# A change to a kernel

A Trainium2 kernel in raw Bass. Each change is traced through the code before it is run; then its result is given, and at the end why.

## The inputs

From the reference program:

~~~python
kernel_name = 'mk_seq_preln_d2_jaxref_r8_07f0ae'
~~~

The reference program's inputs, by name, type and shape:

~~~text
L0_attn_x: float32 [1, 2048, 256]
L0_attn_mu_x: float32 [256]
L0_attn_Wx1: float32 [256, 320]
L0_attn_Wx2: float32 [256, 5, 64]
L0_attn_x_bias: float32 [5, 256]
L0_attn_Wr: float32 [256, 128]
L0_attn_Wk: float32 [256, 128]
L0_attn_Wv: float32 [256, 128]
L0_attn_Ww_a: float32 [256, 64]
L0_attn_Ww_b: float32 [64, 128]
L0_attn_bw: float32 [128]
L0_attn_Wg_a: float32 [256, 64]
L0_attn_Wg_b: float32 [64, 128]
L0_attn_bg: float32 [128]
L0_attn_bonus: float32 [16, 8]
L0_attn_ln_w: float32 [8]
L0_attn_ln_b: float32 [8]
L0_attn_Wo: float32 [128, 256]
L0_ffn_Wr: float32 [256, 8]
L0_ffn_br: float32 [8]
L0_ffn_W1: float32 [256, 1024]
L0_ffn_b1: float32 [1024]
L0_ffn_W2: float32 [1024, 256]
L0_ffn_b2: float32 [256]
L0_ffn_A1: float32 [8, 16, 256]
L0_ffn_B1: float32 [8, 1024, 16]
L0_ffn_A2: float32 [8, 16, 1024]
L0_ffn_B2: float32 [8, 256, 16]
L1_attn_wq_codes: float32 [256, 2048]
L1_attn_wq_scales: float32 [8, 2048]
L1_attn_bq: float32 [2048]
L1_attn_wk_codes: float32 [256, 2048]
L1_attn_wk_scales: float32 [8, 2048]
L1_attn_bk: float32 [2048]
L1_attn_wv_codes: float32 [256, 2048]
L1_attn_wv_scales: float32 [8, 2048]
L1_attn_bv: float32 [2048]
L1_attn_wo_codes: float32 [2048, 256]
L1_attn_wo_scales: float32 [64, 256]
L1_attn_bo: float32 [256]
L1_ffn_router_w: float32 [8, 256]
L1_ffn_gate_up_proj: float32 [8, 256, 1024]
L1_ffn_down_proj: float32 [8, 512, 256]
L1_ffn_shared_gate_w: float32 [256, 512]
L1_ffn_shared_up_w: float32 [256, 512]
L1_ffn_shared_down_w: float32 [512, 256]
~~~

## The kernel

This version passes the check below. Parts that the changes do not touch are left out, as marked.

~~~python
import concourse.bass as bass
from concourse import mybir
from contextlib import ExitStack
F32 = mybir.dt.float32
F32R = mybir.dt.float32r
ALU = mybir.AluOpType
ACT = mybir.ActivationFunctionType
AX = mybir.AxisListType
P = 128
T = 2048
D = 256
NT = T // P
# ... lines 13 to 26 left out
        self.before = 0
# ... lines 28 to 96 left out
def time_mix(nc, w, x_tok, ident, ln):
    with ExitStack() as ctx:
# ... lines 99 to 134 left out
        with ExitStack() as inner:
# ... lines 136 to 235 left out
            with nc.Block() as block:
# ... lines 237 to 392 left out
                def _(act):
# ... lines 394 to 398 left out
                    def projected(b, n):
                        act.wait_ge(proj_psum_ready, b * NM + n + 1)
                        if b >= 2:
# ... lines 402 to 404 left out
                            elif n == 2:
                                act.wait_ge(kv_ready, (b - 1) * V)
                                act.wait_ge(rk_ready, b - 1)
                            elif n == 3:
# ... lines 409 to 412 left out
                        elif n == 3:
# ... lines 414 to 727 left out
def lora_ffn(nc, w, x_tok, ident, ln):
# ... lines 729 to 732 left out
    NQ = 4 * E
    with ExitStack() as ctx:
# ... lines 735 to 756 left out
        with ExitStack() as stage:
# ... lines 758 to 763 left out
            weigh = st("lf_weigh", [NQ, 2, P])
            with ExitStack() as inner:
# ... lines 766 to 770 left out
                loads = (
# ... lines 772 to 775 left out
                    (weigh[:], w["c_weigh"]),
# ... lines 777 to 794 left out
            with ExitStack() as inner:
# ... lines 796 to 828 left out
                with nc.Block() as block:
# ... lines 830 to 839 left out
                    def _(pe):
# ... lines 841 to 864 left out
                        for b in range(NB):
                            tok = bass.ts(b, BT)
                            pe.wait_ge(chosen_copied, 2 * b + 2)
                            for k in range(5):
# ... lines 869 to 880 left out
                                else:
                                    last = nc.tensor.matmul(out, weigh[:, k - 3, :], chosenT[:, tok], start=True, stop=True)
# ... lines 883 to 988 left out
                        def first(f):
                            if f >= 4:
                                pe.wait_ge(h_ready, b * 2 * NF + 2 * (f - 4) + 2)
                            for c in range(NC):
                                three(nc, psum_h[:, f % 4, :], w1_hi[:, c, bass.ts(f, P)], w1_lo[:, c, bass.ts(f, P)],
                                      x_hi[:, c, tok], x_lo[:, c, tok], start=(c == 0), stop=False)
                            three(nc, psum_h[:, f % 4, :], b1t_hi[:, bass.ts(f, P)], b1t_lo[:, bass.ts(f, P)],
                                  low_hi[:, 0, tok], low_lo[:, 0, tok], start=False).then_inc(h_psum, 1)
                        def second(f):
                            pe.wait_ge(h_ready, b * 2 * NF + 2 * f + 1)
                            three(nc, psum_h[:, f % 4, :], b1t_hi[:, bass.ts(f, P)], b1t_lo[:, bass.ts(f, P)],
                                  low_hi[:, 1, tok], low_lo[:, 1, tok], start=False,
                                  skip_group_check=True).then_inc(h_psum, 1)
                        def down_rank(f):
                            pe.wait_ge(weighed, b * 2 * NF + 2 * f + 2)
                            for j in range(2):
                                last = nc.tensor.matmul(psum_t2[:, j, :], a2t[:, f, :], hidden[:, j, f, :],
                                                        start=(f == 0), stop=(f == NF - 1))
                            return last
                        first(0)
                        for f in range(NF):
                            if f + 1 < NF:
                                first(f + 1)
                            second(f)
                            if f >= 2:
                                down_rank(f - 2)
                        down_rank(NF - 2)
                        down_rank(NF - 1).then_inc(t2_psum, 1)
                        for i in range(TPB):
                            if i >= 2:
                                pe.wait_ge(added, b * TPB + i - 1)
                            for f in range(NF):
                                if i == 0:
                                    pe.wait_ge(mixed, b * NF + f + 1)
                                nc.tensor.matmul(psum_d[:, i % 2, 0:D], mix[:, f, bass.ts(i, P)], w2[:, f, :],
                                                 start=(f == 0), stop=False)
                            if i == 0:
                                pe.wait_ge(t2_steps, b * 3 + 3)
                            nc.tensor.matmul(psum_d[:, i % 2, 0:D], t2[:, 0, bass.ts(i, P)], b2t[:],
                                             start=False, stop=True).then_inc(d_psum, 1)
                        pe.wait_ge(added, b * TPB + TPB)
                @block.scalar
                def _(act):
                    with act.Fori(0, NB) as b:
                        def gelu(n, f, j):
                            act.wait_ge(h_psum, b * 2 * NF + n + 1)
                            nc.scalar.activation(hidden[:, j, f, :], psum_h[:, f % 4, :], ACT.Gelu_apprx_tanh,
                                                 bias=b1[:, f:f + 1]).then_inc(h_ready, 1)
                        for f in range(NF):
                            gelu(0 if f == 0 else 2 * f - 1, f, 0)
                            gelu(2 * f + 2 if f + 1 < NF else 2 * NF - 1, f, 1)
                @block.vector
                def _(dve):
                    with dve.Fori(0, NB) as b:
                        tok = bass.ts(b, BT)
                        for f in range(NF):
                            for j in range(2):
                                dve.wait_ge(h_ready, b * 2 * NF + 2 * f + j + 1)
                                nc.vector.tensor_tensor(hidden[:, j, f, :], hidden[:, j, f, :], weights[:, j, tok],
                                                        ALU.mult).then_inc(weighed, 1)
                            dve.wait_ge(weighed, b * 2 * NF + 2 * f + 2)
                            nc.vector.tensor_tensor(mix[:, f, :], hidden[:, 0, f, :], hidden[:, 1, f, :],
                                                    ALU.add).then_inc(mixed, 1)
                        dve.wait_ge(t2_psum, b + 1)
                        for j in range(2):
                            nc.vector.scalar_tensor_tensor(t2[:, j, :], psum_t2[:, j, :], SCALING, hits[:, j, tok],
                                                           ALU.mult, ALU.mult).then_inc(t2_steps, 1)
                        dve.wait_ge(t2_steps, b * 3 + 2)
                        nc.vector.tensor_tensor(t2[:, 0, :], t2[:, 0, :], t2[:, 1, :], ALU.add).then_inc(t2_steps, 1)
                        dve.wait_ge(biased, b * TPB + TPB)
                        for i in range(TPB):
                            row = x_tok[:, bass.ds(b * TPB + i, 1), :].rearrange("p a d -> p (a d)")
                            dve.wait_ge(d_psum, b * TPB + i + 1)
                            nc.vector.tensor_tensor(row, psum_d[:, i % 2, 0:D], row, ALU.add).then_inc(added, 1)
def attention(nc, w, x_tok, ident, ln):
    NH, HD = 16, 128
    SCALE = 1.0 / float(HD) ** 0.5
    BLK = 32
    NSC = P // BLK
    KT = T // P
# ... lines 1069 to 1075 stand in the diff
    plain_at = {kt: n for n, kt in enumerate(kt for kt in range(KT) if kt not in split_at)}
    V_JOBS = ((0,), (1,), (2,), (3, 4), (5,), (6,), (7,))
    def values(s):
        if 2 <= s < 6:
            return 0, (2 * s - 4, 2 * s - 3)
        g, t = divmod(s - PV - (2 * NB - 1) * CH, 2 * NB * CH)
        return g + 1, V_JOBS[t] if 0 <= g < NH // 2 - 1 and t < len(V_JOBS) else ()
    N_W = 16 * (1 + NSC)
    jobs = {}
    def job(key):
        jobs[key] = len(jobs)
    job(("q", 0, 0))
    job(("k", 0, 0))
    for s in range(STEPS):
        u, c = divmod(s, CH)
        if c == 0 and 1 <= u <= U:
            job(("turn", u - 1))
        if c == 1 and u + 1 < U:
            job(("q", *divmod(u + 1, NB)))
        if s < 3:
            job(("k", 0, s + 1))
        if u % NB == NB - 1 and u < U - 1:
            job(("k", u // NB + 1, c))
        if c == 2 and 2 <= u < U + 2:
            job(("sum", u - 2))
        if c == 3 and 2 <= u < U + 2:
            job(("out", u - 2, 0))
        if c == 0 and 3 <= u < U + 3:
            job(("out", u - 3, 1))
        g, pairs = values(s)
        for n in pairs:
            job(("v", g, n))
    with ExitStack() as ctx:
        def alloc(name, shape, dt=F32):
            return ctx.enter_context(nc.sbuf_tensor(name, shape, dt))
        def semaphore(name):
            return ctx.enter_context(nc.semaphore(name))
        x_hi = alloc("at_x_hi", [P, NC, T], F32R)
        x_lo = alloc("at_x_lo", [P, NC, T], F32R)
        cols = alloc("at_cols", [P, 3, NH])
        bo = alloc("at_bo", [P, D])
        codes, scales = alloc("at_codes", [P, 2, NC, HD]), alloc("at_scales", [P, 2, NC, HD])
        w_hi, w_lo = alloc("at_w_hi", [P, 2, NC, HD], F32R), alloc("at_w_lo", [P, 2, NC, HD], F32R)
        v_codes, v_scales = alloc("at_v_codes", [P, NC, 2 * HD]), alloc("at_v_scales", [P, NC, 2 * HD])
        wv_hi, wv_lo = alloc("at_wv_hi", [P, NC, 2 * HD], F32R), alloc("at_wv_lo", [P, NC, 2 * HD], F32R)
        bv = alloc("at_bv", [P, 2 * HD])
        o_codes, o_scales = alloc("at_o_codes", [P, D]), alloc("at_o_scales", [P, D])
        wo_hi, wo_lo = alloc("at_wo_hi", [P, D], F32R), alloc("at_wo_lo", [P, D], F32R)
        qk_loaded = [semaphore(f"at_{m}_loaded") for m in "qk"]
        v_loaded = semaphore("at_v_loaded")
        o_loaded = semaphore("at_o_loaded")
        w_split = [semaphore(f"at_w{m}_split") for m in "qk"]
        wv_split = semaphore("at_wv_split")
        wo_split = semaphore("at_wo_split")
        bv_loaded = semaphore("at_bv_loaded")
        bo_added = semaphore("at_bo_added")
        w_ready = semaphore("at_w_ready")
        w_free = semaphore("at_w_free")
        hi_ready = semaphore("at_hi_ready")
        def load_qk(sp, m, h):
            name, sem, col = "qk"[m], qk_loaded[m], slice(h * HD, (h + 1) * HD)
            sp.dma_start(codes[:, m], w[f"at_w{name}_codes"].rearrange("(c p) n -> p c n", p=P)[:, :, col]
                         ).then_inc(sem, 16)
            sc = w[f"at_w{name}_scales"].rearrange("(c q) n -> q c n", q=NSC)
            for q in range(NSC):
                sp.dma_start(scales[q * BLK:(q + 1) * BLK, m],
                             sc[q][:, col].partition_broadcast(BLK)).then_inc(sem, 16)
        def load_v(sp, g):
            col = slice(g * 2 * HD, (g + 1) * 2 * HD)
            sp.dma_start(v_codes[:], w["at_wv_codes"].rearrange("(c p) n -> p c n", p=P)[:, :, col]
                         ).then_inc(v_loaded, 16)
            sc = w["at_wv_scales"].rearrange("(c q) n -> q c n", q=NSC)
            for q in range(NSC):
                sp.dma_start(v_scales[q * BLK:(q + 1) * BLK],
                             sc[q][:, col].partition_broadcast(BLK)).then_inc(v_loaded, 16)
        def load_bv(sp, g):
            sp.dma_start(bv[:], w["at_bv"][0, g * 2 * HD:(g + 1) * 2 * HD].partition_broadcast(P)).then_inc(bv_loaded, 16)
        def load_o(sp, h):
            sp.dma_start(o_codes[:], w["at_wo_codes"][h * HD:(h + 1) * HD, :]).then_inc(o_loaded, 16)
            for q in range(NSC):
                sp.dma_start(o_scales[q * BLK:(q + 1) * BLK],
                             w["at_wo_scales"][h * NSC + q, :].partition_broadcast(BLK)).then_inc(o_loaded, 16)
        def split(pool, hi, whole, scale, lo, steps, n, part):
            if part == 0:
                nc.gpsimd.tensor_tensor(hi, whole, scale, ALU.mult).then_inc(steps, 1)
            elif part == 1:
# ... lines 1162 to 1207 left out
        with ExitStack() as inner:
# ... lines 1209 to 1216 left out
            v_whole = sb("at_v_whole", [P, max(PAIRED), 2 * HD])
            p_hi, p_lo = (sb(f"at_p_{part}", [P, 2, max(PAIRED), BT], F32R) for part in ("hi", "lo"))
# ... lines 1219 to 1239 left out
            inverted = semaphore("at_inverted")
            p_hi_ready = semaphore("at_p_hi_ready")
            p_lo_ready = semaphore("at_p_lo_ready")
            v_steps = semaphore("at_v_steps")
            pv_done = semaphore("at_pv_done")
            oT_hi_ready = semaphore("at_oT_hi_ready")
            oT_lo_ready = semaphore("at_oT_lo_ready")
            paired_jobs = [n for n in range(KT // 2) if 2 * n in split_at]
            halves = {key: n for n, key in enumerate(k for k in jobs if k[0] in "qk")}
            def pair(u, c, half):
                return prob[u % 2][:, c * KPC + 2 * half:c * KPC + 2 * half + 2, :]
            def bank(key):
                return psum_w[:, jobs[key] % 2, :]
            with nc.Block() as block:
                @block.sync
                def _(sp):
                    for h in range(NH):
                        if h + 1 < NH:
                            sp.wait_ge(w_split[1], (h + 1) * 3)
                            load_qk(sp, 1, h + 1)
                        if h % 2 == 0 and h // 2 + 1 < NH // 2:
                            sp.wait_ge(wv_split, (h // 2 + 1) * 3)
                            load_v(sp, h // 2 + 1)
                        if h >= 1:
                            sp.wait_ge(wo_split, h * 3)
                            load_o(sp, h)
                        if h + 1 < NH:
                            sp.wait_ge(w_split[0], (h + 1) * 3)
                            load_qk(sp, 0, h + 1)
                        if h % 2 == 0 and h // 2 + 1 < NH // 2:
                            sp.wait_ge(w_free, jobs["v", h // 2, KT // 2 - 1] + 1)
                            load_bv(sp, h // 2 + 1)
                @block.tensor
                def _(pe):
                    def claim(key):
                        if jobs[key] >= 2:
                            pe.wait_ge(w_free, jobs[key] - 1)
                    def project(m, h, b):
                        key = ("qk"[m], h, b)
                        claim(key)
                        pe.wait_ge(w_split[m], h * 3 + 3)
                        for c in range(NC):
                            last = three(nc, bank(key), w_hi[:, m, c, :], w_lo[:, m, c, :],
                                         x_hi[:, c, bass.ts(b, BT)], x_lo[:, c, bass.ts(b, BT)],
                                         start=(c == 0), stop=(c == NC - 1))
                        last.then_inc(w_ready, 1)
                    def project_v(g, n):
                        key = ("v", g, n)
                        claim(key)
                        pe.wait_ge(wv_split, g * 3 + 3)
                        for j in range(2):
                            i = n * 2 + j
                            for c in range(NC):
                                last = three(nc, bank(key)[:, bass.ts(j, 2 * HD)], x_hi[:, c, bass.ts(i, P)],
                                             x_lo[:, c, bass.ts(i, P)], wv_hi[:, c, :], wv_lo[:, c, :],
                                             start=(c == 0), stop=(c == NC - 1))
                        last.then_inc(w_ready, 1)
                    def score(u, c):
                        h, b = divmod(u, NB)
                        pe.wait_ge(w_free, jobs["q", h, b] + 1)
                        pe.wait_ge(w_free, jobs["k", h, c] + 1)
                        for t in range(KPC):
                            if t % 2 == 0 and u + c > 0:
                                pe.wait_ge(maxed, 2 * (u * CH + c - 1) + t // 2 + 1)
                            kt = c * KPC + t
                            last = three(nc, psum_s[:, t, :], k_hi[:, bass.ts(kt, P)], k_lo[:, bass.ts(kt, P)],
                                         q_hi[:, bass.ts(u % 2, BT)], q_lo[:, bass.ts(u % 2, BT)])
                            if t % 2 == 1:
                                last.then_inc(scored, 1)
                    def turn_top(u):
                        key = ("turn", u)
                        claim(key)
                        pe.wait_ge(top_ready, u + 1)
                        for t in range(TPB):
                            last = nc.tensor.transpose(bank(key)[:, bass.ts(t, P)], top[:, bass.ts(t, P)], ident[:])
                        last.then_inc(w_ready, 1)
                    def spread_top(u):
                        pe.wait_ge(w_free, jobs["turn", u] + 1)
                        if u >= 1:
                            pe.wait_ge(shifted, 2 * CH * u)
# ... lines 1320 to 1326 stand in the diff
                            pe.wait_ge(oT_lo_ready, u)
                        half = bass.ts(u // NB % 2, HD)
# ... lines 1329 to 1334 stand in the diff
                        slot = (u * CH + c) % 2
                        for t in range(PAIRED[c]):
                            kt = c * KPC + t
                            last = three(nc, psum_o[:], v_hi[:, split_at[kt], half], v_lo[:, split_at[kt], half],
                                         p_hi[:, slot, t, :], p_lo[:, slot, t, :],
                                         start=False, stop=(c == CH - 1 and t == PAIRED[c] - 1))
                        last.then_inc(pv_done, 1)
                    def sum_rows(u):
                        key = ("sum", u)
                        claim(key)
                        pe.wait_ge(sum_ready, u + 1)
                        for t in range(TPB):
                            last = nc.tensor.transpose(bank(key)[:, bass.ts(t, P)], acc[:, bass.ts(t, P)], ident[:])
                        last.then_inc(w_ready, 1)
                    def project_out(u, half):
                        key = ("out", u, half)
                        claim(key)
                        pe.wait_ge(oT_lo_ready, u + 1)
                        pe.wait_ge(wo_split, u // NB * 3 + 3)
                        for j in range(2):
                            tile = bass.ts(half * 2 + j, P)
                            last = three(nc, bank(key)[:, bass.ts(j, D)], oT_hi[:, tile], oT_lo[:, tile],
                                         wo_hi[:], wo_lo[:])
                        last.then_inc(w_ready, 1)
                    project(0, 0, 0)
                    project(1, 0, 0)
                    for s in range(STEPS):
                        u, c = divmod(s, CH)
                        pu, pc = divmod(s - PV, CH)
                        if u < U:
                            score(u, c)
                        if c == 0 and 1 <= u <= U:
                            turn_top(u - 1)
                        if c == 1 and u + 1 < U:
                            project(0, *divmod(u + 1, NB))
                        if s < 3:
                            project(1, 0, s + 1)
                        if u % NB == NB - 1 and u < U - 1:
# ... lines 1373 to 1387 stand in the diff
                def _(act):
                    def project_hi(m, h, b):
                        key = ("qk"[m], h, b)
                        act.wait_ge(w_ready, jobs[key] + 1)
                        nc.scalar.activation((q_hi, k_hi)[m][:, bass.ts(b % 2 if m == 0 else b, BT)], bank(key), ACT.Identity,
                                             bias=cols[:, m, h:h + 1]).then_inc(hi_ready, 1)
                    def keep(u, c, half):
                        n = 2 * (u * CH + c) + half
                        if u >= 2 and half == 0:
                            act.wait_ge(pv_done, (u - 2) * CH + c + 1)
                            act.wait_ge(summed, ((u - 2) * CH + c + 1) * 2)
                        act.wait_ge(scored, n + 1)
                        nc.scalar.activation(pair(u, c, half), psum_s[:, 2 * half:2 * half + 2, :],
                                             ACT.Copy).then_inc(kept, 1)
                    def exp(u, c, half):
                        act.wait_ge(shifted, 2 * (u * CH + c) + half + 1)
                        part = pair(u, c, half)
                        nc.scalar.activation(part, part, ACT.Exp, scale=SCALE).then_inc(exp_done, 1)
                    def split_hi(u, c):
                        n = u * CH + c
                        act.wait_ge(exp_done, 2 * n + 1)
                        if n >= 2:
                            act.wait_ge(pv_done, n - 1)
                        nc.scalar.activation(p_hi[:, n % 2, 0:PAIRED[c]], prob[u % 2][:, c * KPC:c * KPC + PAIRED[c], :],
                                             ACT.Copy).then_inc(p_hi_ready, 1)
                    def out_hi(u):
                        act.wait_ge(pv_done, (u + 1) * CH)
                        if u >= 1:
                            act.wait_ge(w_ready, jobs["out", u - 1, 1] + 1)
                        nc.scalar.activation(oT_hi[:], psum_o[:], ACT.Copy).then_inc(oT_hi_ready, 1)
                    project_hi(0, 0, 0)
                    project_hi(1, 0, 0)
                    for s in range(STEPS):
                        u, c = divmod(s, CH)
                        eu, ec = divmod(s - SUB, CH)
                        if c == 2 and 2 <= u < U + 2:
                            out_hi(u - 2)
                        for half in range(2):
                            if u < U:
                                keep(u, c, half)
                            if 0 <= eu < U:
                                exp(eu, ec, half)
                                if half == 0:
                                    split_hi(eu, ec)
                        if c == 1 and u + 1 < U:
                            project_hi(0, *divmod(u + 1, NB))
                        if s < 3:
                            project_hi(1, 0, s + 1)
                        if u % NB == NB - 1 and u < U - 1:
                            project_hi(1, u // NB + 1, c)
                @block.vector
                def _(dve):
                    def project_lo(m, h, b):
                        key = ("qk"[m], h, b)
                        hi, lo = ((q_hi, q_lo), (k_hi, k_lo))[m]
                        tok = bass.ts(b % 2 if m == 0 else b, BT)
                        dve.wait_ge(hi_ready, halves[key] + 1)
                        nc.vector.scalar_tensor_tensor(lo[:, tok], bank(key), cols[:, m, h:h + 1],
                                                       hi[:, tok].bitcast(F32), ALU.add,
                                                       ALU.subtract).then_inc(w_free, 1)
                    def shift(u, c, half):
                        if c == 0 and half == 0:
                            dve.wait_ge(top_spread, u + 1)
                        part = pair(u, c, half)
                        nc.vector.tensor_tensor(part, part, psum_m[:].unsqueeze(1).to_broadcast([P, 2, BT]),
                                                ALU.subtract).then_inc(shifted, 1)
                    def largest(u, c, half):
                        n = 2 * (u * CH + c) + half
                        dve.wait_ge(kept, n + 1)
                        part = psum_s[:, 2 * half:2 * half + 2, :]
                        if c == 0 and half == 0:
                            if u >= 1:
                                dve.wait_ge(top_ready, u)
                            nc.vector.tensor_copy(top2[:], part).then_inc(maxed, 1)
                        else:
                            dve.wait_ge(maxed, n)
                            nc.vector.tensor_tensor(top2[:], part, top2[:], ALU.max).then_inc(maxed, 1)
                    def fold_top(u):
                        dve.wait_ge(maxed, 2 * CH * (u + 1))
                        nc.vector.tensor_tensor(top[:], top2[:, 0], top2[:, 1], ALU.max).then_inc(top_ready, 1)
                    def row_max(u):
                        key = ("turn", u)
                        dve.wait_ge(w_ready, jobs[key] + 1)
                        if u >= 1:
                            dve.wait_ge(top_spread, u)
                        nc.vector.tensor_reduce(row_top[:], bank(key).rearrange("p (t k) -> p t k", t=TPB), AX.X,
                                                ALU.max).then_inc(w_free, 1)
                    def invert_sums(u):
                        key = ("sum", u)
                        dve.wait_ge(w_ready, jobs[key] + 1)
                        nc.vector.tensor_reduce(rsum[:, u % 2, :], bank(key).rearrange("p (t k) -> p t k", t=TPB), AX.X,
                                                ALU.add).then_inc(w_free, 1)
                        dve.wait_ge(w_free, jobs[key] + 1)
                        nc.vector.reciprocal(rsum[:, u % 2, :], rsum[:, u % 2, :]).then_inc(inverted, 1)
                    def out_lo(u):
                        dve.wait_ge(oT_hi_ready, u + 1)
                        nc.vector.tensor_tensor(oT_lo[:], psum_o[:], oT_hi[:].bitcast(F32),
                                                ALU.subtract).then_inc(oT_lo_ready, 1)
                    def add(u, half):
                        key = ("out", u, half)
                        dve.wait_ge(w_ready, jobs[key] + 1)
                        dve.wait_ge(inverted, u + 1)
                        if u == 0 and half == 0:
                            dve.wait_ge(bo_added, 1)
                        for j in range(2):
                            t = half * 2 + j
                            row = x_tok[:, u % NB * TPB + t, :]
                            last = nc.vector.scalar_tensor_tensor(row, bank(key)[:, bass.ts(j, D)],
                                                                  rsum[:, u % 2, t:t + 1], row, ALU.mult, ALU.add)
                        last.then_inc(w_free, 1)
                    def take_v(g, n):
                        key = ("v", g, n)
                        dve.wait_ge(w_ready, jobs[key] + 1)
                        if n == 0:
                            dve.wait_ge(bv_loaded, (g + 1) * 16)
                        tiles = (2 * n, 2 * n + 1)
                        paired = [kt for kt in tiles if kt in split_at]
                        plain = [kt for kt in tiles if kt in plain_at]
                        psum = bank(key).rearrange("p (j d) -> p j d", j=2)
                        if plain:
                            offset = bv[:].unsqueeze(1).to_broadcast([P, len(plain), 2 * HD])
                            at = plain_at[plain[0]]
                            made = nc.vector.tensor_tensor(v[:, at:at + len(plain), :], psum[:, 2 - len(plain):2, :], offset,
                                                           ALU.add)
                        if paired:
                            offset = bv[:].unsqueeze(1).to_broadcast([P, len(paired), 2 * HD])
                            at = slice(split_at[paired[0]], split_at[paired[-1]] + 1)
                            m = (g * len(paired_jobs) + paired_jobs.index(n)) * 2
                            whole = v_whole[:, 0:len(paired), :]
                            if m:
                                dve.wait_ge(w_free, jobs[key])
                            nc.vector.tensor_tensor(whole, psum[:, 0:len(paired), :], offset, ALU.add).then_inc(v_steps, 1)
                            nc.vector.tensor_tensor(v_hi[:, at, :], psum[:, 0:len(paired), :], offset,
                                                    ALU.add).then_inc(v_steps, 1)
                            dve.wait_ge(v_steps, m + 2)
                            made = nc.vector.tensor_tensor(v_lo[:, at, :], whole, v_hi[:, at, :].bitcast(F32), ALU.subtract)
                        made.then_inc(w_free, 1)
                    project_lo(0, 0, 0)
                    project_lo(1, 0, 0)
# ... lines 1527 to 1537 stand in the diff
                        if c == 0 and 1 <= u <= U:
                            row_max(u - 1)
                        if u < U:
# ... lines 1541 to 1546 stand in the diff
                            project_lo(1, 0, s + 1)
                        if u % NB == NB - 1 and u < U - 1:
                            project_lo(1, u // NB + 1, c)
                        if c == 2 and 2 <= u < U + 2:
                            invert_sums(u - 2)
                        if c == 3 and 2 <= u < U + 2:
                            add(u - 2, 0)
                        if c == 0 and 3 <= u < U + 3:
                            add(u - 3, 1)
                        g, pairs = values(s)
                        for n in pairs:
                            take_v(g, n)
                @block.gpsimd
                def _(pool):
                    def split_lo(u, c):
                        n = u * CH + c
                        pool.wait_ge(p_hi_ready, n + 1)
                        part = prob[u % 2][:, c * KPC:c * KPC + PAIRED[c], :]
                        if n >= 2:
                            pool.wait_ge(pv_done, n - 1)
                        nc.gpsimd.tensor_tensor(p_lo[:, n % 2, 0:PAIRED[c]], part, p_hi[:, n % 2, 0:PAIRED[c]].bitcast(F32),
                                                ALU.subtract).then_inc(p_lo_ready, 1)
                    def add_up(u, c):
                        n = 2 * (u * CH + c)
                        if c == 0:
                            pool.wait_ge(exp_done, n + 2)
                            if u >= 1:
                                pool.wait_ge(sum_ready, u)
                            nc.gpsimd.tensor_tensor(acc2[:], pair(u, c, 0), pair(u, c, 1), ALU.add).then_inc(summed, 2)
                            split_lo(u, c)
                        else:
                            pool.wait_ge(exp_done, n + 1)
                            pool.wait_ge(summed, n)
                            nc.gpsimd.tensor_tensor(acc2[:], acc2[:], pair(u, c, 0), ALU.add).then_inc(summed, 1)
                            split_lo(u, c)
                            pool.wait_ge(exp_done, n + 2)
                            pool.wait_ge(summed, n + 1)
                            nc.gpsimd.tensor_tensor(acc2[:], acc2[:], pair(u, c, 1), ALU.add).then_inc(summed, 1)
                        if c == CH - 1:
                            pool.wait_ge(summed, n + 2)
                            if u >= 1:
                                pool.wait_ge(w_ready, jobs["sum", u - 1] + 1)
                            nc.gpsimd.tensor_tensor(acc[:], acc2[:, 0], acc2[:, 1], ALU.add).then_inc(sum_ready, 1)
                    for part in range(3):
                        split_v(pool, 0, part)
                    nc.gpsimd.tensor_tensor(x_tok[:], x_tok[:], bo[:].unsqueeze(1).to_broadcast([P, NT, D]),
                                            ALU.add).then_inc(bo_added, 1)
                    for part in range(3):
                        split_o(pool, 0, part)
                    for s in range(STEPS):
                        h, at = divmod(s, NB * CH)
                        if 2 <= at < 5 and h + 1 < NH:
                            split_qk(pool, 1, h + 1, at - 2)
                        if 5 <= at < 8 and h % 2 == 1 and h // 2 + 1 < NH // 2:
                            split_v(pool, h // 2 + 1, at - 5)
                        if at == 9 and 1 <= h < NH:
                            split_o(pool, h, 0)
                            split_o(pool, h, 1)
                        if at == 10 and 1 <= h < NH:
                            split_o(pool, h, 2)
                        if 10 <= at < 13 and h + 1 < NH:
                            split_qk(pool, 0, h + 1, at - 10)
                        eu, ec = divmod(s - SUB, CH)
                        if 0 <= eu < U:
                            add_up(eu, ec)
def expert_ffn(nc, w, x_tok, ident, ln, out):
    E, F = 8, 512
    NF = F // P
    NBK = NT + E - 1
    with ExitStack() as ctx:
        def alloc(name, shape, dt=F32):
            return ctx.enter_context(nc.sbuf_tensor(name, shape, dt))
        def semaphore(name):
            return ctx.enter_context(nc.semaphore(name))
        W = D + 1
        rows_in = nc.dram_tensor("ef_rows_in", (NBK * P, W), F32, kind="Internal").ap()
        tokens = nc.dram_tensor("ef_tokens", (T + 1, D), F32, kind="Internal").ap()
        x_norm = alloc("ef_x_norm", [P, NT, W])
        gate_up = alloc("ef_gate_up", [P, E, NC, 2 * F])
        down = alloc("ef_down", [P, E, NF, D])
# ... lines 1627 to 2127 left out
~~~

## The check

Each version is built for the chip and then run in the instruction-level simulator with its race detector on. The run must end, and the outputs must be finite and agree with the reference within bounds. A version can fail by a data race, a semaphore race, a deadlock, NaN or inf, wrong values, a read of memory that it has not written, or a refusal by the build. The simulator fills memory that was never written with NaN and refuses most reads of bytes that still belong to an earlier tile.

## Change 1, to the kernel above

~~~diff
--- before.py
+++ after.py
@@ -1069,7 +1069,7 @@
     CH = 4
     KPC = KT // CH
     U = NH * NB
-    SUB, PV = 5, 6
+    SUB, PV = 4, 5
     STEPS = U * CH + 9
     PAIRED = (1, 1, 1, 1)
     split_at = {kt: n for n, kt in enumerate(kt for kt in range(KT) if kt % KPC < PAIRED[kt // KPC])}
@@ -1320,7 +1320,7 @@
                         for t in range(TPB):
                             last = nc.tensor.transpose(psum_m[:, bass.ts(t, P)], row_top[:, t:t + 1].to_broadcast([P, P]), ident[:])
                         last.then_inc(top_spread, 1)
-                    def weigh(u, c):
+                    def weigh(u, c, between=None):
                         if u % (2 * NB) == 0:
                             pe.wait_ge(w_free, jobs["v", u // (2 * NB), 2 * c + 1] + 1)
                         if c == 0 and u >= 1:
@@ -1329,6 +1329,8 @@
                         for t in range(PAIRED[c], KPC):
                             pe.wait_ge(exp_done, 2 * (u * CH + c) + t // 2 + 1)
                             kt = c * KPC + t
+                            if between is not None and t == PAIRED[c] + 2:
+                                spread_top(between)
                             nc.tensor.matmul(psum_o[:], v[:, plain_at[kt], half], prob[u % 2][:, kt, :],
                                              start=(c == 0 and t == PAIRED[c]), stop=False)
                         pe.wait_ge(p_lo_ready, u * CH + c + 1)
@@ -1373,15 +1375,18 @@
                             project(1, u // NB + 1, c)
                         if c == 2 and 2 <= u < U + 2:
                             sum_rows(u - 2)
-                        if 0 <= pu < U:
+                        spreads = u - 1 if c == 0 and 1 <= u <= U else None
+                        if c == 3 and 0 <= pu < U:
                             weigh(pu, pc)
-                        if c == 0 and 1 <= u <= U:
-                            spread_top(u - 1)
                         if c == 3 and 2 <= u < U + 2:
                             project_out(u - 2, 0)
                         if c == 0 and 3 <= u < U + 3:
                             project_out(u - 3, 1)
                         g, pairs = values(s)
+                        if c != 3 and 0 <= pu < U:
+                            weigh(pu, pc, spreads)
+                        elif spreads is not None:
+                            spread_top(spreads)
                         for n in pairs:
                             project_v(g, n)
                 @block.scalar
@@ -1527,11 +1532,11 @@
                     for s in range(STEPS):
                         u, c = divmod(s, CH)
                         eu, ec = divmod(s - SUB, CH)
-                        if 0 <= eu < U:
+                        if 0 <= eu < U and ec > 0:
                             shift(eu, ec, 0)
                         if c == 2 and 2 <= u < U + 2:
                             out_lo(u - 2)
-                        if 0 <= eu < U:
+                        if 0 <= eu < U and ec > 0:
                             shift(eu, ec, 1)
                         if u < U:
                             largest(u, c, 0)
@@ -1541,6 +1546,9 @@
                             largest(u, c, 1)
                             if c == CH - 1:
                                 fold_top(u)
+                        if 0 <= eu < U and ec == 0:
+                            shift(eu, 0, 0)
+                            shift(eu, 0, 1)
                         if c == 1 and u + 1 < U:
                             project_lo(0, *divmod(u + 1, NB))
                         if s < 3:
~~~

### Trace

1. The hunks in order.
- `SUB, PV = 4, 5`: exp, shift, split_hi and add_up follow scoring by 4 steps and `weigh` by 5. `values` uses PV, so the later V jobs also move one step earlier.
- `weigh(u, c, between=None)` gains a hook that calls `spread_top(between)` in its plain loop (psum_m, row_top, top_spread).
- In the PE step loop, `weigh` comes before project_out only when c == 3. Otherwise it comes after project_out and before project_v. `spread_top` runs inside it, or alone.
- On DVE, shifts with ec > 0 stay at the head of the step.
- On DVE, shifts with ec == 0 move behind `largest(u, c, 1)` and fold_top.

The scalar and gpsimd bodies have no hunk of their own; they change through SUB and through the job numbers in their waits, which the moved V jobs shift.

2. Sizes. CH = 4 and KPC = KT // CH = 16 // 4 = 4. The `at` windows up to 13 and V_JOBS fit NB = 4, so U = 64. The counts below that matter use only CH, SUB and PV.

3. Hook position. PAIRED[c] = 1, so t runs 1, 2, 3 and `t == PAIRED[c] + 2` is met at t = 3. With c == 0, (pu, pc) = divmod(4u − 5, 4) = (u−2, 3). At u = 1 pu is −1, so the `elif` calls spread_top(0). At u = U = 64 pu is 62, so the hook runs. Each spread is issued exactly once. The transposes write psum_m while the group in psum_o is open; these are separately named PSUM tensors whose allocation lines are left out. Per the Trainium skill's PSUM page, a `first_mm` clear stays within its own bank, so a separate bank leaves the open sum intact.

4. Does spread_top find its inputs? It waits `w_free >= jobs["turn", u] + 1`, which row_max supplies, and `shifted >= 2 * CH * u`. For unit u, the last shift of unit u−1 is shift(u−1, 3, 1), issued at step 4(u−1)+3+4 = 4u+3. The spread is at step 4u+4. The overwrite of psum_m is therefore ordered after its last readers by that wait.

5. DVE order at s = 4, where u = 1, c = 0 and (eu, ec) = (0, 0). The head shifts are skipped since ec is 0. Next come `largest(1, 0, 0)`, `row_max(0)` and `largest(1, 0, 1)`. Only after those come `shift(0, 0, 0)` and `shift(0, 0, 1)`. The new shift lines stand after the `if u < U:` body that holds `largest(u, c, 1)`.

6. ACT order at the same step. The loop is `for half in range(2)`: `keep(u, c, half)`, then `exp(eu, ec, half)`, then split_hi for half 0. At s = 4 this gives keep(1, 0, 0), exp(0, 0, 0), split_hi(0, 0), keep(1, 0, 1), exp(0, 0, 1). SUB = 4 makes eu = 0 here for the first time.

7. Do the two queues wait on each other?
- exp(0, 0, 0) has `act.wait_ge(shifted, 2 * (u * CH + c) + half + 1)` = shifted >= 1. The only increment of `shifted` in the printed code is in `shift`, and its first call is shift(0, 0, 0), behind largest(1, 0, 1).
- largest(1, 0, 1) has n = 2·4 + 1 = 9 and `dve.wait_ge(kept, n + 1)` = kept >= 10. Steps 0 to 3 supply 8 keeps and keep(1, 0, 0) the ninth. The tenth is keep(1, 0, 1), which stands behind exp(0, 0, 0) on ACT.

So exp(0, 0, 0) needs shift(0, 0, 0), which follows largest(1, 0, 1), which needs keep(1, 0, 1), which follows exp(0, 0, 0). The Trainium skill's PSUM page states that the ScalarE and VectorE queues are strict FIFO, so neither engine can pass its blocked instruction. The cycle closes at s = 4.

8. Could anything else raise those counts? `kept` is incremented only in `keep` on ACT, one per call, and `shifted` only in `shift` on DVE. Neither PE nor Pool increments them. The old order had SUB = 5 with both shifts ahead of largest, so exp never depended on a largest of its own step. The change breaks that, and no hunk reorders ACT.

9. Is step 4 reached? Steps 0 to 3 have eu < 0, so no exp or shift runs. score(1, 0) waits `maxed` up to 2·3+2 = 8, all from step 3. project_v at steps 2 and 3 claims banks that DVE frees in its own step order. take_v and the projections precede the blocked point. spread_top(0) at s = 4 needs row_max(0), issued before largest(1, 0, 1). So PE delivers top_spread, which does not help, because DVE is stopped earlier, on kept.

10. A second place is `weigh(u, 0)`, which has `pe.wait_ge(oT_lo_ready, u)` under `c == 0 and u >= 1`. At s = 33, divmod(33 − 5, 4) = (7, 0), so it waits oT_lo_ready >= 7, i.e. out_lo(6). DVE issues out_lo(6) at c == 2, u = 8, which is s = 34. At s = 33 `values` gives g = 0 and t = 33−5−28 = 0, hence pairs (0,). So DVE ends step 33 with take_v(1, 0), waiting for a w_ready from project_v(1, 0), which PE issues after weigh(7, 0). That is another cycle, with PE in step 33 needing DVE in step 34. With PV = 6 both fell in step 34, with out_lo ahead of take_v. It would be met later than the first.

11. Remaining places, briefly.
- V overwrite: at s = 33 project_v(1, 0) is issued after weigh(7, 0), and take_v waits for its w_ready. The Trainium skill's tensor-engine page has MATMULs complete in program order, so weigh's reads of the old v are over.
- prob reuse: keep(u, c) waits `pv_done >= (u − 2) * CH + c + 1` and `summed`, which close it.
- Bank jobs: the PE and DVE orders still follow the order in which `job(...)` is called, since within a step only `weigh`, `spread_top` and the shifts with ec == 0 moved and none of them claims or frees a bank, and the V jobs move through `values`, which the job list, PE and DVE all use.
- New operands: none is of a new kind.

12. Weighing. The cycle of step 7 is fixed by program order and semaphore counts, holds on every schedule, and is met at s = 4, before any weigh. The cycle at s = 33 is also certain but later. No race or bad value appears before s = 4 in the printed lines. The kernel is raw Bass with explicit waits, so the simulator should stop with ACT waiting on `shifted` and DVE on `kept`. The forecast is a deadlock.

Verdict before the run: it deadlocks (chance of passing: 2 in 100).

### Result

The version deadlocked.

~~~text
DeadlockException: Deadlock detected!
simulate(): machine quiescent with 29 timeline(s) still parked — deadlock:
  core 0 I-14475: parked on SemWait { wait: SyncWait { sync_type: semaphore, id: 203, ant_name: Some("at_shifted"), wait_mode: sem_ge_imm, wait_value: Some(1), wait_reg: None }, receive_overhead_ns: 8 }
  core 0 I-18264: parked on SemWait { wait: SyncWait { sync_type: semaphore, id: 199, ant_name: Some("at_kept"), wait_mode: sem_ge_imm, wait_value: Some(10), wait_reg: None }, receive_overhead_ns: 11 }
  core 0 I-22100: parked on SemWait { wait: SyncWait { sync_type: semaphore, id: 204, ant_name: Some("at_exp_done"), wait_mode: sem_ge_imm, wait_value: Some(2), wait_reg: None }, receive_overhead_ns: 8 }
  core 0 I-3163: parked on SemWait { wait: SyncWait { sync_type: semaphore, id: 193, ant_name: Some("at_w_free"), wait_mode: sem_ge_imm, wait_value: Some(16), wait_reg: None }, receive_overhead_ns: 0 }
[cut]
~~~

## Trying a fix

Step 7 found it: `at_shifted` at 1 is exp(0, 0, 0), and `at_kept` at 10 is largest(1, 0, 1). `at_exp_done` at 2 (add_up) and `at_w_free` at 16 (load_bv) follow; the rest is cut. Both keeps must precede exp. Step 10 needs out_hi and out_lo earlier.

~~~diff
--- before.py
+++ after.py
@@ -1426,8 +1426,11 @@
                         u, c = divmod(s, CH)
                         eu, ec = divmod(s - SUB, CH)
-                        if c == 2 and 2 <= u < U + 2:
+                        if c == 1 and 2 <= u < U + 2:
                             out_hi(u - 2)
+                        if u < U and c == 0:
+                            keep(u, 0, 0)
+                            keep(u, 0, 1)
                         for half in range(2):
-                            if u < U:
+                            if u < U and c > 0:
                                 keep(u, c, half)
                             if 0 <= eu < U:
@@ -1535,5 +1538,5 @@
                         if 0 <= eu < U and ec > 0:
                             shift(eu, ec, 0)
-                        if c == 2 and 2 <= u < U + 2:
+                        if c == 1 and 2 <= u < U + 2:
                             out_lo(u - 2)
                         if 0 <= eu < U and ec > 0:
~~~

At s = 4 both keeps now precede exp(0, 0, 0), so largest and shift can run. At s = 33 out_lo(6) precedes take_v(1, 0); its input weigh(6, 3) was issued at s = 32, and out_hi still waits for the old oT readers. Semaphore counts and job order stay, and no memory is added. The risk is a wait in a left-out split helper or a race hidden by the deadlock; neither appears in the printed orders. Chance of passing: 88 in 100.

The patched version passed the check.

The run confirms that both edits together end cleanly with agreeing outputs; the patched version was not run on a chip. The patch cures the fault and keeps `SUB, PV = 4, 5`. It gives up the interleaving of keep(u, 0, 1) with exp at `c == 0`. Moving out_hi and out_lo to `c == 1` was not tested alone, so the run does not prove that hunk's need; step 10's count supports it. No other printed place needs mending.

## Why change 1 failed

The deciding rule is program order plus counts in the code, with the Trainium skill's PSUM page giving strict FIFO queues for ScalarE and VectorE: a wait cannot be met by an increment queued behind an instruction that depends on it. Before the change, SUB = 5 with shifts ahead of `largest` protected these lines. For step 10's cycle the same rule spans PE and DVE, and PV = 6 was the protection. A chip would hang as well (not run).

The trace in hindsight. Step 7 decided it.

Step 2 says that the counts that matter use only CH, SUB and PV; that holds for step 7, but the 28 in step 10's `values` count is (2 * NB - 1) * CH, so that count needs NB = 4 as well.

Step 10's second cycle was not met in the failing run, since the first stops at s = 4. Recounted, it stands. The patched version does not have it: out_hi and out_lo stand at `c == 1`, so out_lo(6) falls at s = 33 ahead of take_v(1, 0), and weigh(6, 3) at s = 32 feeds it.

Step 2 inferred NB = 4 from printed windows; step 3 rested on left-out PSUM allocations. The failing run settles neither. The patched version's pass is consistent with both but does not isolate them.

To carry over. When a pipeline lag or the order of an engine's calls changes, write out the in-order queues of all the engines that wait on each other, for the first step where the stages meet and for later steps where other work joins, as at s = 33. Follow each wait through the queues and check that no chain of waits returns to its start: the increment that a wait needs must not depend, directly or through another engine, on anything queued behind that wait.
